# A change to a kernel

A Trainium2 kernel in raw Bass. Each change is traced through the code before it is run; then its result is given, and at the end why.

## The inputs

From the reference program:

~~~python
kernel_name = 'mk_flamingo_gated_d1_seqx_r8_1fc653'
~~~

The reference program's inputs, by name, type and shape:

~~~text
x: float32 [8, 256, 128]
ctx_512: float32 [8, 256, 64]
g_xattn: float32 [1]
g_ffn: float32 [1]
L0_xattn_Wk: float32 [128, 128]
L0_xattn_bk: float32 [128]
L0_xattn_Wq: float32 [128, 128]
L0_xattn_bq: float32 [128]
L0_xattn_Wv: float32 [128, 128]
L0_xattn_bv: float32 [128]
L0_xattn_Wck: float32 [64, 128]
L0_xattn_bck: float32 [128]
L0_xattn_Wcq: float32 [128, 128]
L0_xattn_bcq: float32 [128]
L0_xattn_Wcv: float32 [64, 128]
L0_xattn_bcv: float32 [128]
L0_xattn_Wp: float32 [128, 128]
L0_xattn_bp: float32 [128]
L0_ffn_router_weight: float32 [16, 128]
L0_ffn_router_bias: float32 [16]
L0_ffn_w_gate: float32 [16, 64, 128]
L0_ffn_w_up: float32 [16, 64, 128]
L0_ffn_w_down: float32 [16, 128, 64]
~~~

## The kernel

This version passes the check below. Parts that the changes do not touch are left out, as marked.

~~~python
import concourse.bass as bass
from concourse import mybir
from contextlib import ExitStack
FP32 = mybir.dt.float32
BF16 = mybir.dt.bfloat16
ALU = mybir.AluOpType
ACT = mybir.ActivationFunctionType
AX = mybir.AxisListType
B, T, C, CC, H, E, I = 8, 256, 128, 64, 16, 16, 64
D = C // H
NQ = T // 128
SCALE = D ** -0.5
EPS = 1e-5
# ... lines 14 to 18 left out
PARTS = 3
BLOCK = PARTS * D
STACK = PARTS * BLOCK
SHIFT_ROW = STACK
ROW_TOKENS = 3
ROWS = 48
MASKED = STACK + 1 + ROWS
AT = (2.0 ** 40, 2.0 ** -12, 2.0 ** -64)
FROM = (2.0 ** -70, 2.0 ** -18, 2.0 ** 34)
LATER = 2.0 ** 92
VW = 32
SUM_COL = D
CROSS, SELF = 0, 1
NB = E * I // 128
SLOTS = 3
NX = 3
# ... lines 35 to 44 left out
NC2 = len(S2_CHUNKS)
# ... lines 46 to 50 left out
CROSS_C1 = len(S1_CHUNKS)
S1_CHUNKS += [(SELF, 0, 4 * g, 4, 128) for g in range(4)] + [(SELF, 1, 2 * g, 2, 256) for g in range(8)]
NC1 = len(S1_CHUNKS)
# ... lines 54 to 59 stand in the diff
ORDERS = {
    'pe': '''
# ... lines 62 to 113 left out
        down:6:1 down:6:2 down:6:3 down:6:4 down:6:5 down:6:6 down:6:7 ga:7 combT:7 up:7 sprd:7 ga:7:1 up:7:1 sprd:7:1
# ... lines 115 to 122 stand in the diff
        v_e:2 exp_e:1:1 xnT_e:3 exp_e:1:2 exp_e:1:3 proj_e:3 exp_e:1:4 exp_e:1:5 proj_e:3:1 exp_e:1:6 sh_e:1:1
# ... lines 124 to 149 left out
        rt:6 exp_e:7:22 exp_e:7:23 exp_e:7:24 exp_e:7:25 exp_e:7:26 exp_e:7:27 combT_e:6 pv_e:7:1 tanh:6 tanh:6:1
# ... lines 151 to 157 stand in the diff
        tmax:1:10 tmax:1:11 tmax:1:12 tmax:1:13 tmax:1:14 tmax:1:15 tmax:1:16 tmax:1:17 tmax:1:18 tmax:1:19 m:0
# ... lines 159 to 183 left out
        tup:5:3 route:6 route:6:1 route:6:2 route:6:3 m:7 route:6:4 route:6:5 out:5 swish:6 m:7:1 tup:6 swish:6:1
# ... lines 185 to 191 stand in the diff
        yadd:3 sp3:6 rstd1:7 fhc:2 sp1:6:1 sp3:6:1 xn1:7 fhc:2:1 xres:5 rstd2:3 xn2:3 fhc:2:2 fhc:2:3 sp1:7 sp3:7
        yadd:4 fhc:3 sp1:7:1 fhc:3:1 rstd2:4 xn2:4 fhc:3:2 fhc:3:3 sp3:7:1 yadd:5 xres:6 fhc:4 fhc:4:1 rstd2:5 fhc:4:2
# ... lines 194 to 202 stand in the diff
        kst:6 pd0:6:1 pd1:6:1 pd2:6:1 kst:6:1 shd:5:1 qst:6:1 pd0:7 cout:3 pd1:7 pd2:7 cin:3 shd:6 kst:7 st:2 qst:7
# ... lines 204 to 208 left out
        what, b, n = (word.split(":") + ["0"])[:3]
        yield what, int(b), int(n)
MISC = ("xnT", "proj", "vproj", "shift", "y", "yT", "wp", "xn2T", "logits", "combT")
EARLY = 3
MISC_USES = [word for word in order("pe") if word[0] in MISC and not (word[0] == "proj" and word[1] < EARLY)]
def misc_number(what, b, n=0):
    return MISC_USES.index((what, b, n))
def build(nc, x, ctxT, w_model, w_ctx, cols, rows, w_pairs, w_down_in, out):
    stack = ExitStack()
    with stack:
        def sb(name, shape, dt=FP32):
            return stack.enter_context(nc.sbuf_tensor(name, shape, dt))
        def sem(name):
            return stack.enter_context(nc.semaphore(name))
        w_model_sb = sb("w_model_sb", [C, 5 * C + E])
# ... lines 224 to 230 left out
        cols_sb = sb("cols_sb", [C, 6])
        bias_q = sb("bias_q", [C, 2])
# ... lines 233 to 235 left out
        bp_row = sb("bp_row", [128, C])
# ... lines 237 to 245 stand in the diff
        xn = sb("xn", [128, NQ, C])
        xnT = sb("xnT", [C, T])
        proj = sb("proj", [C, 2, 2 * T])
        rest = sb("rest", [C, 2, 2 * T])
        part = sb("part", [C, 2, PARTS, 2 * T], BF16)
# ... lines 251 to 258 stand in the diff
        y_self = sb("y_self", [128, NQ, C])
# ... lines 260 to 263 left out
        stats2, mean2, rstd2 = sb("stats2", [128, NQ, 6]), sb("mean2", [128, NQ, 2]), sb("rstd2", [128, NQ])
# ... lines 265 to 271 left out
        r_ein, r_eout = sb("r_ein", [128, NQ, 20]), sb("r_eout", [128, NQ, 20])
# ... lines 273 to 279 stand in the diff
        f_h = sb("f_h", [128, NB, T])
        y_out = sb("y_out", [128, NQ, C])
        q_scr = nc.dram_tensor("q_scr", (2, 2, PARTS, D, H, T), BF16).ap()
        k_scr = nc.dram_tensor("k_scr", (2, 2, D, PARTS, H, T), BF16).ap()
        c_scr = nc.dram_tensor("c_scr", (E, T), FP32).ap()
        bank = [stack.enter_context(nc.psum_tensor(f"bank{n}", [128, 512], FP32)) for n in range(8)]
        max_bank, exp_bank, pv_bank, gate_bank, up_bank, misc = bank[0:2], bank[2:4], bank[4], bank[5], bank[6], bank[7]
# ... lines 287 to 306 stand in the diff
        exp_scores, exp_done = sem("exp_scores"), sem("exp_done")
        pv_done, pv_copied = sem("pv_done"), sem("pv_copied")
        y_step, y_added = sem("y_step"), sem("y_added")
        proj_ready = [sem("proj_ready_cross"), sem("proj_ready_self")]
# ... lines 311 to 317 stand in the diff
        expert_step, spread_ready, spread_done = sem("expert_step"), sem("spread_ready"), sem("spread_done")
        gates_ready, out_made = sem("gates_ready"), sem("out_made")
        ups_ready, ups_free, down_done = sem("ups_ready"), sem("ups_free"), sem("down_done")
        f_tanh_done, f_gate_done, f_hc_done = sem("f_tanh_done"), sem("f_gate_done"), sem("f_hc_done")
        stored = sem("stored")
        block = stack.enter_context(nc.Block())
        def ge(eng, s, v):
            if v > 0:
                eng.wait_ge(s, v)
        def misc_evacuated(eng, what, b, n=0):
            if b >= 0:
                eng.wait_ge(misc_free, misc_number(what, b, n) + 1)
        def misc_filled(eng, what, b, n=0):
# ... lines 331 to 427 stand in the diff
                for e2 in range(2):
                    src = c_scr.rearrange("(j e) t -> e j t", e=2)[e2].partition_broadcast(I)
                    sp.dma_start(comb[e2 * I:(e2 + 1) * I, :, :], src).then_inc(comb_in, 16)
            def store_out(b):
                sp.wait_ge(out_made, b + 1)
                sp.dma_start(out[b].rearrange("(n p) c -> p n c", p=128), y_out[:, :, :]).then_inc(stored, 16)
            for what, b, n in order("sp"):
                if what == "load":
                    load_x(b)
                elif what == "w":
# ... lines 438 to 453 stand in the diff
                    load_stack(sp, b, n, 1)
# ... lines 455 to 460 left out
                elif what == "st":
# ... lines 462 to 469 stand in the diff
            nc.gpsimd.memset(ident[:, :], 0.0).then_inc(const_step, 1)
# ... lines 471 to 505 stand in the diff
                    last = nc.gpsimd.tensor_scalar(dst[:, n, :], src[:, n, :], mv[:, n, 0:1], rs[:, n:n + 1], ALU.subtract, ALU.mult)
                last.then_inc(done, 1)
            def residual(b):
# ... lines 509 to 512 left out
                nc.gpsimd.tensor_tensor(x_res[:, b % 2], x_in[:, b % NX],
                                        bp_row[:, :].unsqueeze(1).broadcast_to([128, NQ, C]), ALU.add).then_inc(res_done, 1)
# ... lines 515 to 518 left out
            def mark_experts():
                for kind in (CROSS, SELF):
                    pool.wait_ge(split[kind], B * PARTS)
                at = expert_of.rearrange("e (f u) -> e f u", u=I)
                nc.gpsimd.memset(at, 1.0).then_inc(expert_step, 1)
                pool.wait_ge(expert_step, 1)
                nc.gpsimd.affine_select(out=at, in_=at, compare_op=ALU.is_equal, fill=0.0, base=0,
                                        pattern=[[1, E], [0, I]], channel_multiplier=-1).then_inc(expert_step, 1)
            def combine(b, j):
# ... lines 528 to 531 left out
                    pool.wait_ge(comb_in, b * 32 + 32)
# ... lines 533 to 545 stand in the diff
                elif what == "xres":
# ... lines 547 to 551 left out
                elif what == "yadd":
# ... lines 553 to 559 stand in the diff
                elif what == "marks":
# ... lines 561 to 564 left out
        def _(act):
            act.wait_ge(w_rows, 16)
            nc.scalar.activation(gate[:, 0:2], gates, ACT.Tanh).then_inc(gate_made, 1)
            def project(b, kind):
                src, done = (misc, misc_free) if b >= EARLY else ((gate_bank, up_bank)[kind], proj_free[kind])
                if b < EARLY:
                    act.wait_ge(proj_ready[kind], b + 1)
# ... lines 572 to 588 stand in the diff
                act.wait_ge(v_cleared, b % 2 + 1)
# ... lines 590 to 593 left out
                last.then_inc(misc_free, 1)
            def shift(b, n):
                kind = n % 2
                misc_filled(act, "shift", b, n)
                if b > 0:
# ... lines 599 to 606 stand in the diff
                if seq >= NP:
# ... lines 608 to 610 left out
            def evacuate_pv(b, kind):
                act.wait_ge(pv_done, b * 8 + 4 * kind + 4)
                misc_filled(act, "y", b - 1, kind)
                nc.scalar.activation(y_raw[:, kind, :], pv_bank[:, :], ACT.Copy).then_inc(pv_copied, 1)
# ... lines 615 to 628 left out
            for what, b, n in order("act"):
                if what == "xnT_e":
                    misc_filled(act, "xnT", b)
                    misc_filled(act, "vproj", b - 1)
                    nc.scalar.activation(xnT[:, :], misc[:, 0:T], ACT.Copy).then_inc(misc_free, 1)
# ... lines 634 to 637 left out
                elif what == "v_e":
# ... lines 639 to 650 stand in the diff
                    evacuate_pv(b, n)
                elif what == "yT_e":
                    transposed_y(b)
                elif what == "xn2T_e":
# ... lines 655 to 658 left out
                    nc.scalar.activation(xn2T[:, :], misc[:, 0:T], ACT.Copy).then_inc(misc_free, 1)
                elif what == "rt":
                    misc_filled(act, "logits", b)
                    ge(act, comb_done, b)
                    nc.scalar.activation(r_tanh[:, :, :], misc[:, 0:NQ * E].rearrange("p (n e) -> p n e", n=NQ), ACT.Tanh,
                                         scale=0.5).then_inc(misc_free, 1)
# ... lines 665 to 671 stand in the diff
                    tanh(b, n)
        @block.tensor
        def _(pe):
# ... lines 675 to 688 stand in the diff
                for n in range(nh):
# ... lines 690 to 698 left out
            def exp_chunk(b, s):
                kind, kt, h0, nh, q0 = S2_CHUNKS[s]
# ... lines 701 to 719 left out
            def weigh_values(b, p):
# ... lines 721 to 727 left out
                for odd in range(2):
                    for kt in range(NQ):
                        for n in range(4):
# ... lines 731 to 733 left out
                            nh, q0 = S2_CHUNKS[chunk][3:]
# ... lines 735 to 739 left out
            def transposes(src):
                for n in range(NQ):
                    last = pe.transpose(misc[:, n * 128:(n + 1) * 128], src[:, n, :], ident[:, :])
# ... lines 743 to 758 stand in the diff
                if what == "xnT":
                    pe.wait_ge(xn_done, b + 1)
                    last = transposes(xn)
# ... lines 762 to 767 stand in the diff
                        last = pe.matmul(misc[:, T + m * 128:T + (m + 1) * 128], ctx_in[:, b % NX, m * 128:(m + 1) * 128], w_cv,
                                         start=True, stop=True)
# ... lines 770 to 778 stand in the diff
                        for p in range(2):
# ... lines 780 to 791 left out
                elif what == "logits":
                    misc_evacuated(pe, "xn2T", b)
                    for m in range(NQ):
# ... lines 795 to 802 stand in the diff
                    e0 = (2 * j + n) * 128
                    last = pe.matmul(bank_of[:, n * T:(n + 1) * T], w[:, e0:e0 + 128], xn2T[:, :], start=True, stop=True)
                return last
            def gates_of(b, j):
                if j == 0:
                    misc_evacuated(pe, "xn2T", b)
                    if b == 0:
# ... lines 810 to 821 stand in the diff
                if j == 0:
# ... lines 823 to 829 left out
            def spread_weights(b, j):
                if j == 0:
                    misc_evacuated(pe, "combT", b)
                    pe.wait_ge(expert_step, 2)
# ... lines 834 to 840 stand in the diff
                if what == "max":
# ... lines 842 to 859 left out
        def _(dve):
            nc.vector.memset(w_ctx_sb[CC:C, :], 0.0).then_inc(ctx_padded, 1)
            nc.vector.memset(ctx_in[CC:C, :, :], 0.0).then_inc(ctx_padded, 1)
# ... lines 863 to 865 left out
            nc.vector.memset(r_big[:, :], -PAD)
# ... lines 867 to 874 stand in the diff
            def stats(src, st, mv, b, step, done):
                for n in range(NQ):
                    nc.vector.bn_stats(st[:, n, :], src[:, n, :]).then_inc(step, 1)
                dve.wait_ge(step, NQ * (b + 1))
                for n in range(NQ):
                    last = nc.vector.bn_aggr(mv[:, n, :], st[:, n, :])
                last.then_inc(done, 1)
            def take_max(b, k):
                kind, qt, h0, nh, keys = S1_CHUNKS[k]
# ... lines 884 to 890 stand in the diff
                v = misc[:, :].rearrange("p (a v) -> p a v", v=VW // 2)
                nc.vector.reciprocal(recip[:, :].unsqueeze(2), v[:, :, SUM_COL:SUM_COL + 1]).then_inc(y_step, 1)
# ... lines 893 to 977 left out
            for what, b, n in order("dve"):
# ... lines 979 to 984 left out
                elif what == "xnv2":
                    misc_filled(dve, "xn2T", b - 1)
# ... lines 987 to 992 stand in the diff
# ... lines 993 to 1048 left out
~~~

## The check

Each version is built for the chip and then run in the instruction-level simulator with its race detector on. The run must end, and the outputs must be finite and agree with the reference within bounds. A version can fail by a data race, a semaphore race, a deadlock, NaN or inf, wrong values, a read of memory that it has not written, or a refusal by the build. The simulator fills memory that was never written with NaN and refuses most reads of bytes that still belong to an earlier tile. The race detector takes semaphore waits and drains, with what follows from them, as order. Queue order serves between TensorE's matmuls and transposes, except in the row-tile case below; on another engine it does not order a compute instruction's write after an earlier compute instruction's read, whatever the distance. It also counts as data races, when nothing orders them, two engines on one PSUM bank and 32-partition quadrant, reads included; two matmuls from different row tiles of one tiling mode into one bank and quadrant; and two Pool instructions in which different Q7 cores both read or both write the same 16 partitions, the cores being counted from each operand's start partition. A wait on an engine's compute instruction covers its earlier compute instructions. Most reads of SBUF or PSUM bytes last written under another tensor's name are refused, padding included.

## Change 1, to the kernel above

~~~diff
--- before.py
+++ after.py
@@ -54,6 +54,7 @@
 LAST_OF_KIND1 = (CROSS_C1, NC1)
 LAST_OF_KIND2 = (CROSS_C2, NC2)
 STACK_DMAS = (1 + PARTS, 2 + PARTS)
+FIRST_COPIES = 2 * PARTS
 GP = NB // 2
 ROUTE_STEPS = 16
 ROUTE_WORDS = (0, 3, 6, 9, 12, 14, 16)
@@ -115,8 +116,8 @@
         ga:7:2 up:7:2 sprd:7:2 ga:7:3 sprd:7:3 up:7:3 down:7 down:7:1 down:7:2 down:7:3 down:7:4 down:7:5 down:7:6
         down:7:7''',
     'act': '''
-        xnT_e:0 proj_e:0 part0:0 pd0:0 proj_e:0:1 v_e:0 part0:0:1 qh:0 pd0:0:1 xnT_e:1 proj_e:1 part0:1 qh:0:1
-        proj_e:1:1 qst:0:1 part0:1:1 v_e:1 xnT_e:2 proj_e:2:1 sh_e:0 proj_e:2 sh_e:0:2 exp_e:0 exp_e:0:1 part0:2
+        xnT_e:0 proj_e:0 fk:0 proj_e:0:1 fk:0:1 fk:0:2 v_e:0 fk:0:3 fk:0:4 fk:0:5 xnT_e:1 proj_e:1 part0:1
+        proj_e:1:1 part0:1:1 v_e:1 xnT_e:2 proj_e:2:1 sh_e:0 proj_e:2 sh_e:0:2 exp_e:0 exp_e:0:1 part0:2
         exp_e:0:2 exp_e:0:3 exp_e:0:4 exp_e:0:5 exp_e:0:6 exp_e:0:7 exp_e:0:8 exp_e:0:9 sh_e:0:1 exp_e:0:10 exp_e:0:11
         exp_e:0:12 exp_e:0:13 exp_e:0:14 exp_e:0:15 exp_e:0:16 exp_e:0:17 part0:2:1 exp_e:0:18 exp_e:0:19 exp_e:0:20
         exp_e:0:21 exp_e:0:22 exp_e:0:23 pv_e:0 exp_e:0:24 exp_e:0:25 sh_e:1 exp_e:0:26 exp_e:0:27 pv_e:0:1 exp_e:1
@@ -151,7 +152,7 @@
         yT_e:7 tanh:6:2 tanh:6:3 xn2T_e:7 rt:7 tanh:7 combT_e:7 tanh:7:1 sprd_e:7 sprd_e:7:1 tanh:7:2 sprd_e:7:2
         tanh:7:3 sprd_e:7:3''',
     'dve': '''
-        stats1:0 xnv:0 scale:0 stats1:1 sp1:0 sp3:0 stats1:2 tmax:0 stats1:3 tmax:0:1 tmax:0:2 tmax:0:3 tmax:0:4
+        stats1:0 xnv:0 scale:0 gate:0 stats1:1 tri:0 tri:0:1 sp1:0 sp3:0 sp1:0:1 sp3:0:1 stats1:2 tri:0:2 tri:0:3 tri:0:4 tri:0:5 tmax:0 stats1:3 tmax:0:1 tmax:0:2 tmax:0:3 tmax:0:4
         tmax:0:5 tmax:0:6 sp1:1 tmax:0:7 tmax:0:8 tmax:0:9 tmax:0:10 sp3:1 tmax:0:11 tmax:0:12 tmax:0:13 tmax:0:14
         tmax:0:15 tmax:0:16 tmax:0:17 tmax:0:18 tmax:0:19 tmax:0:20 tmax:0:21 tmax:0:22 tmax:0:23 tmax:0:24 tmax:0:25
         tmax:0:26 tmax:0:27 tmax:1 tmax:1:1 tmax:1:2 tmax:1:3 tmax:1:4 tmax:1:5 tmax:1:6 tmax:1:7 tmax:1:8 tmax:1:9
@@ -185,7 +186,7 @@
         tup:6:1 x1:7 stats2:7 swish:6:2 tup:6:2 xnv2:7 swish:6:3 tup:6:3 route:7 route:7:1 route:7:2 route:7:3 out:6
         route:7:4 route:7:5 swish:7 tup:7 swish:7:1 tup:7:1 swish:7:2 tup:7:2 swish:7:3 tup:7:3 out:7''',
     'pool': '''
-        rstd1:0 more:0 xres:0 rstd1:1 vclear:0 xn1:1 sp1:0:1 sp3:0:1 rstd1:2 xn1:2 vclear:0:1 sp1:1:1 sp3:1:1 sp1:2
+        masks:0 rstd1:0 rows:0 xres:0 rstd1:1 xn1:1 vclear:0 rstd1:2 xn1:2 vclear:0:1 sp1:1:1 sp3:1:1 sp1:2
         sp3:2 xres:1 rstd1:3 sp1:2:1 xn1:3 sp3:2:1 yadd:0 sp1:3 sp3:3 rstd2:0 xn2:0 rstd1:4 xres:2 sp1:3:1 sp3:3:1
         xn1:4 sp1:4 yadd:1 sp3:4 rstd1:5 sp1:4:1 fhc:0 fhc:0:1 fhc:0:2 rstd2:1 xn2:1 sp3:4:1 xres:3 xn1:5 fhc:0:3
         sp1:5 sp3:5 yadd:2 sp1:5:1 sp3:5:1 fhc:1 fhc:1:1 rstd2:2 xn2:2 fhc:1:2 rstd1:6 fhc:1:3 xres:4 xn1:6 sp1:6
@@ -194,9 +195,9 @@
         xn2:5 fhc:4:3 yadd:6 rstd2:6 xn2:6 marks:7 fhc:5 fhc:5:1 fhc:5:2 fhc:5:3 xres:7 yadd:7 rstd2:7 fhc:6 fhc:6:1
         fhc:6:2 fhc:6:3 fhc:7 fhc:7:1 fhc:7:2 fhc:7:3''',
     'sp': '''
-        load:0 w:0 load:1 load:2 ones:0 pd1:0 pd2:0 load:3 kh:0 pd1:0:1 pd2:0:1 kh:0:1 pd0:1 kst:0:1 tri:0 shd:0 pd2:1
-        pd1:1 pd1:1:1 pd0:1:1 pd2:1:1 shd:0:2 qst:1 kst:1 qst:1:1 shd:0:1 pd2:2 kst:1:1 tri:0:1 pd1:2 pd0:2 pd1:2:1
-        pd0:2:1 pd2:2:1 shd:1 qst:2 kst:2 qst:2:1 tri:0:2 shd:1:1 kst:2:1 load:4 experts:0 pd0:3 shd:2 pd1:3 pd2:3
+        load:0 w:0 load:1 load:2 ones:0 fq:0 fq:0:1 fq:0:2 load:3 fq:0:3 fq:0:4 fq:0:5 pd0:1 pd2:1 pd1:1 shd:0
+        pd1:1:1 pd0:1:1 pd2:1:1 shd:0:2 qst:1 kst:1 qst:1:1 shd:0:1 pd2:2 kst:1:1 pd1:2 pd0:2 pd1:2:1
+        pd0:2:1 pd2:2:1 shd:1 qst:2 kst:2 qst:2:1 shd:1:1 kst:2:1 load:4 experts:0 pd0:3 shd:2 pd1:3 pd2:3
         pd0:3:1 load:5 kst:3 qst:3 pd2:3:1 pd1:3:1 shd:2:1 kst:3:1 cout:0 qst:3:1 cin:0 pd0:4 pd2:4 pd1:4 shd:3 kst:4
         qst:4 pd2:4:1 load:6 pd1:4:1 pd0:4:1 kst:4:1 shd:3:1 qst:4:1 cout:1 pd0:5 pd1:5 pd2:5 cin:1 pd0:5:1 st:0 shd:4
         pd2:5:1 qst:5 kst:5 pd1:5:1 qst:5:1 shd:4:1 kst:5:1 cout:2 load:7 cin:2 pd0:6 pd1:6 pd2:6 shd:5 st:1 qst:6
@@ -237,9 +238,9 @@
         gate = sb("gate", [128, 3])
         minus_half = sb("minus_half", [128, NQ])
         ident = sb("ident", [128, 128])
-        tri_q, tri_k = (sb(n, [ROWS, 128 + ROWS * ROW_TOKENS], BF16) for n in ("tri_q", "tri_k"))
+        tri_q, tri_k = (sb(n, [128, 128 + ROWS * ROW_TOKENS], BF16) for n in ("tri_q", "tri_k"))
         zero_row = sb("zero_row", [H, T], BF16)
-        ones_row = sb("ones_row", [2 * H, T], BF16)
+        ones_row = sb("ones_row", [H, T], BF16)
         x_in = sb("x_in", [128, NX, NQ, C])
         ctx_in = sb("ctx_in", [C, NX, T])
         stats1, mean1, rstd1 = sb("stats1", [128, NQ, 6]), sb("mean1", [128, NQ, 2]), sb("rstd1", [128, NQ])
@@ -251,8 +252,8 @@
         q_stack = sb("q_stack", [128, SLOTS, 2, H, T], BF16)
         k_stack = sb("k_stack", [128, SLOTS, 2, H, T], BF16)
         v_ext = sb("v_ext", [128, 2, 2, NQ * H // 2, 3, VW // 2])
-        row_max = sb("row_max", [128, 2, NQ, H])
-        shiftT = sb("shiftT", [H, 2, T], BF16)
+        row_max = sb("row_max", [128, 2, H, NQ])
+        shiftT = sb("shiftT", [NQ * H, 2, 128], BF16)
         probs = sb("probs", [128, NP, 512])
         y_raw = sb("y_raw", [128, 2, 512])
         recip = sb("recip", [128, NQ * H])
@@ -273,7 +274,7 @@
         r_e8, r_etop = sb("r_e8", [128, NQ, 8]), sb("r_etop", [128, NQ, 8])
         r_sel, r_w = sb("r_sel", [128, NQ, E + 1]), sb("r_w", [128, NQ, E])
         r_sum = sb("r_sum", [128, NQ])
-        combT = sb("combT", [E, T])
+        combT = sb("combT", [NQ * E, T])
         expert_of = rest[0:E].rearrange("e k x -> e (k x)")
         comb = sb("comb", [128, NB, T])
         f_tanh, f_gate = sb("f_tanh", [128, 2 * T]), sb("f_gate", [128, 2 * T])
@@ -287,20 +288,21 @@
         spread_bank = (*max_bank, *exp_bank)
         w_first, w_rows, w_experts = sem("w_first"), sem("w_rows"), sem("w_experts")
         ones_in = sem("ones_in")
-        const_step, const_made = sem("const_step"), sem("const_made")
-        tri_step, tri_in = sem("tri_step"), [sem(f"tri_in{s}") for s in range(SLOTS)]
+        const_step, const_made, rows_made = sem("const_step"), sem("const_made"), sem("rows_made")
+        tri_step, tri_made = sem("tri_step"), sem("tri_made")
+        masks_in = [sem(f"masks_in{s}") for s in range(SLOTS)]
         v_clear_step, v_cleared = sem("v_clear_step"), sem("v_cleared")
         scaled, gate_made = sem("scaled"), sem("gate_made")
-        x_loaded = [sem(f"x_loaded{n}") for n in range(NX)]
+        x_loaded, ctx_loaded = ([sem(f"{what}_loaded{n}") for n in range(NX)] for what in ("x", "ctx"))
         ctx_padded = sem("ctx_padded")
         stats_done, stats_step = sem("stats_done"), sem("stats_step")
-        rstd_done, rstd_step = sem("rstd_done"), sem("rstd_step")
+        rstd_done = sem("rstd_done")
         xn_done = sem("xn_done")
         split = [sem("split_cross"), sem("split_self")]
         rest_done = [sem("rest_cross"), sem("rest_self")]
         part_out = [[sem(f"part{n}_out_{kind}") for n in range(PARTS)] for kind in ("cross", "self")]
         stack_in = [[sem(f"stack_in{s}_cross"), sem(f"stack_in{s}_self")] for s in range(SLOTS)]
-        first_heads_in, first_shift_in = sem("first_heads_in"), sem("first_shift_in")
+        first_shift_in = sem("first_shift_in")
         res_done = sem("res_done")
         max_scores, max_taken = sem("max_scores"), sem("max_taken")
         shift_in = [[sem(f"shift_in{s}_cross"), sem(f"shift_in{s}_self")] for s in range(2)]
@@ -311,7 +313,7 @@
         proj_free = [sem("proj_free_cross"), sem("proj_free_self")]
         misc_ready, misc_free = sem("misc_ready"), sem("misc_free")
         stats2_done, stats2_step = sem("stats2_done"), sem("stats2_step")
-        rstd2_done, rstd2_step = sem("rstd2_done"), sem("rstd2_step")
+        rstd2_done = sem("rstd2_done")
         xn2_done = sem("xn2_done")
         route_step, comb_done = sem("route_step"), sem("comb_done")
         comb_stored, comb_in = sem("comb_stored"), sem("comb_in")
@@ -331,97 +333,114 @@
             if b >= 0:
                 eng.wait_ge(misc_ready, misc_number(what, b, n) + 1)
         def x_here(eng, b):
-            eng.wait_ge(x_loaded[b % NX], 32 * (b // NX) + 32)
+            eng.wait_ge(x_loaded[b % NX], 16 * (b // NX) + 16)
+        def ctx_here(eng, b):
+            eng.wait_ge(ctx_loaded[b % NX], 16 * (b // NX) + 16)
         def last_shift(b, kind):
             return 2 if b == 0 and kind == CROSS else kind
+        def stores_of_part(b):
+            return 16 * FIRST_COPIES + 32 * b if b >= 0 else 0
         def stack_here(eng, b, kind):
-            if b == 0 and kind == CROSS:
-                eng.wait_ge(first_heads_in, 64)
-            if b >= 0:
-                eng.wait_ge(stack_in[b % SLOTS][kind], STACK_DMAS[kind] * 16 * (b // SLOTS + 1))
+            if b == 0:
+                for n in range(PARTS):
+                    eng.wait_ge(part_out[kind][n], stores_of_part(0))
+            elif b > 0:
+                loads, uses = STACK_DMAS[kind], b // SLOTS + (b % SLOTS > 0)
+                without_zeros = kind == SELF and b % SLOTS > 0
+                eng.wait_ge(stack_in[b % SLOTS][kind], 16 * (loads * uses - without_zeros))
+        def first_rest(eng, kind):
+            src = (gate_bank, up_bank)[kind]
+            for at, bias in ((0, bias_q[:, 1 - kind:2 - kind]), (T, cols_sb[:, 3 - kind:4 - kind])):
+                last = eng.scalar_tensor_tensor(out=rest[:, kind, at:at + T], in0=src[:, at:at + T], scalar=bias,
+                                                in1=part[:, kind, 0, at:at + T], op0=ALU.add, op1=ALU.subtract)
+            last.then_inc(rest_done[kind], 1)
         def split_step(eng, b, kind, n):
             src, rem, prt = proj[:, kind, :], rest[:, kind, :], part[:, kind]
             if n == 1:
                 eng.wait_ge(split[kind], b * PARTS + 1)
-                eng.tensor_tensor(rem, src, prt[:, 0, :], ALU.subtract).then_inc(rest_done[kind], 1)
+                if b == 0:
+                    first_rest(eng, kind)
+                else:
+                    eng.tensor_tensor(rem, src, prt[:, 0, :], ALU.subtract).then_inc(rest_done[kind], 1)
                 eng.wait_ge(rest_done[kind], b + 1)
-                ge(eng, part_out[kind][1], 32 * b)
+                ge(eng, part_out[kind][1], stores_of_part(b - 1))
                 eng.tensor_scalar(prt[:, 1, :], rem, 1.0, None, ALU.mult).then_inc(split[kind], 1)
             else:
                 eng.wait_ge(split[kind], b * PARTS + 2)
-                ge(eng, part_out[kind][2], 32 * b)
+                ge(eng, part_out[kind][2], stores_of_part(b - 1))
                 eng.tensor_tensor(prt[:, 2, :], rem, prt[:, 1, :], ALU.subtract).then_inc(split[kind], 1)
         def store_part(eng, b, kind, n):
             eng.wait_ge(split[kind], b * PARTS + n + 1)
-            if n == 0:
+            if n == 0 and b > 2:
                 stack_here(eng, b - 2, kind)
             q, k = part[:, kind, n, 0:T], part[:, kind, n, T:2 * T]
             eng.dma_start(q_scr[b % 2, kind, n].rearrange("d h x -> (d h) x"), q).then_inc(part_out[kind][n], 16)
             eng.dma_start(k_scr[b % 2, kind, :, n], k).then_inc(part_out[kind][n], 16)
-        def load_rows(eng, qk, b, kind, heads, signal):
-            src = (q_scr, k_scr)[qk][b % 2, kind].rearrange("p r h x -> (p r) h x")[:, heads].rearrange("r h x -> r (h x)")
+        def copy_first(eng, qk, kind, n):
+            eng.wait_ge(split[kind], n + 1)
+            if kind == SELF:
+                eng.wait_ge(masks_in[0], 2)
+            src = part[:, kind, n, qk * T:(qk + 1) * T]
+            for i in range(PARTS):
+                if qk == 0:
+                    to = q_stack[n * BLOCK + i:(n + 1) * BLOCK:PARTS, 0, kind]
+                else:
+                    to = k_stack[i * BLOCK + n:(i + 1) * BLOCK:PARTS, 0, kind]
+                eng.dma_start(to, src).then_inc(part_out[kind][n], 16)
+        def load_stack(eng, b, kind, qk):
+            for n in range(PARTS):
+                eng.wait_ge(part_out[kind][n], stores_of_part(b))
+            ge(eng, exp_scores, (b - SLOTS) * NC2 + LAST_OF_KIND2[kind])
+            if kind == SELF and b < SLOTS:
+                eng.wait_ge(masks_in[b], 2)
+            src = (q_scr, k_scr)[qk][b % 2, kind].rearrange("p r h x -> (p r) h x").rearrange("r h x -> r (h x)")
+            here = stack_in[b % SLOTS][kind]
             if qk == 0:
                 src = src.unsqueeze(1).broadcast_to([BLOCK, PARTS, src.shape[1]])
-                eng.dma_start(q_stack[0:STACK, b % SLOTS, kind, heads], src).then_inc(signal, 16)
+                eng.dma_start(q_stack[0:STACK, b % SLOTS, kind], src).then_inc(here, 16)
+                if kind == SELF and b >= SLOTS:
+                    eng.dma_start(q_stack[SHIFT_ROW:SHIFT_ROW + 1, b % SLOTS, SELF], zero_row[:, :]).then_inc(here, 16)
             else:
                 for i in range(PARTS):
-                    eng.dma_start(k_stack[i * BLOCK:(i + 1) * BLOCK, b % SLOTS, kind, heads], src).then_inc(signal, 16)
-        def load_stack(eng, b, kind, qk):
-            for n in range(PARTS):
-                eng.wait_ge(part_out[kind][n], 32 * b + 32)
-            ge(eng, exp_scores, (b - SLOTS) * NC2 + LAST_OF_KIND2[kind])
-            load_rows(eng, qk, b, kind, slice(0, H), stack_in[b % SLOTS][kind])
-            if kind == SELF and qk == 0:
-                if b == 0:
-                    eng.wait_ge(const_step, 4)
-                eng.dma_start(q_stack[SHIFT_ROW:SHIFT_ROW + 1, b % SLOTS, SELF], zero_row[:, :]).then_inc(stack_in[b % SLOTS][SELF], 16)
-        def load_first(eng, qk, half):
-            for n in range(PARTS):
-                eng.wait_ge(part_out[CROSS][n], 32)
-            heads = slice(half * H // 2, (half + 1) * H // 2)
-            load_rows(eng, qk, 0, CROSS, heads, stack_in[0][CROSS] if half else first_heads_in)
+                    eng.dma_start(k_stack[i * BLOCK:(i + 1) * BLOCK, b % SLOTS, kind], src).then_inc(here, 16)
+        def place_masks(eng, qk, s):
+            eng.wait_ge(tri_made, 2)
+            st, tri = ((q_stack, tri_q), (k_stack, tri_k))[qk]
+            eng.tensor_copy(st[64:128, s, SELF], tri[64:128, 0:T].unsqueeze(1).broadcast_to([64, H, T])).then_inc(masks_in[s], 1)
         @block.sync
         def _(sp):
             def load_x(b):
                 misc_filled(sp, "vproj", b - NX)
                 ge(sp, xn_done, b - NX + 1)
                 ge(sp, res_done, b - NX + 1)
-                s = x_loaded[b % NX]
-                sp.dma_start(x_in[:, b % NX], x[b].rearrange("(n p) c -> p n c", p=128)).then_inc(s, 16)
-                sp.dma_start(ctx_in[0:CC, b % NX], ctxT[:, b]).then_inc(s, 16)
+                sp.dma_start(x_in[:, b % NX], x[b].rearrange("(n p) c -> p n c", p=128)).then_inc(x_loaded[b % NX], 16)
+                sp.dma_start(ctx_in[0:CC, b % NX], ctxT[:, b]).then_inc(ctx_loaded[b % NX], 16)
             def load_weights():
                 sp.dma_start(w_model_sb[:, :], w_model).then_inc(w_first, 16)
                 sp.dma_start(w_ctx_sb[0:CC, :], w_ctx).then_inc(w_first, 16)
                 sp.dma_start(cols_sb[:, :], cols).then_inc(w_first, 16)
                 sp.dma_start(rows_sb[:, :], rows.partition_broadcast(128)).then_inc(w_rows, 16)
             def place_constants():
-                sp.wait_ge(const_step, 4)
+                sp.wait_ge(rows_made, 2)
                 for s in range(SLOTS):
-                    sp.dma_start(k_stack[SHIFT_ROW:SHIFT_ROW + 1, s], ones_row[:, :]).then_inc(ones_in, 16)
-            def place_masks(s):
-                if s == 0:
-                    sp.wait_ge(const_made, 3)
-                else:
-                    sp.wait_ge(tri_in[0], 32)
-                for st, tri in ((q_stack, tri_q), (k_stack, tri_k)):
-                    first = tri[:, 0:T].unsqueeze(1).broadcast_to([ROWS, H, T])
-                    src = first if s == 0 else st[SHIFT_ROW + 1:MASKED, 0, SELF]
-                    sp.dma_start(st[SHIFT_ROW + 1:MASKED, s, SELF], src).then_inc(tri_in[s], 16)
+                    sp.dma_start(k_stack[SHIFT_ROW:SHIFT_ROW + 1, s, CROSS], ones_row[:, :]).then_inc(ones_in, 16)
             def load_experts():
                 sp.dma_start(w_pairs_sb[:, :, :], w_pairs).then_inc(w_experts, 16)
                 sp.dma_start(w_down[:, :, :], w_down_in).then_inc(w_experts, 16)
             def set_shift(b, n):
                 kind = n % 2
                 misc_evacuated(sp, "shift", b, n)
+                heads, signal = slice(0, H), shift_in[b % 2][kind]
                 if b == 0 and kind == CROSS:
                     heads = slice(H // 2 * (n // 2), H // 2 * (n // 2 + 1))
-                    sp.dma_start(q_stack[SHIFT_ROW:SHIFT_ROW + 1, 0, CROSS, heads], shiftT[heads, CROSS, :]).then_inc(shift_in[0][CROSS] if n else first_shift_in, 16)
-                    return
-                sp.dma_start(q_stack[SHIFT_ROW:SHIFT_ROW + 1, b % SLOTS, kind], shiftT[:, kind, :]).then_inc(shift_in[b % 2][kind], 16)
+                    signal = signal if n else first_shift_in
+                rows_out = (heads.stop - heads.start) * NQ
+                to = q_stack[SHIFT_ROW:SHIFT_ROW + 1, b % SLOTS, kind, heads].rearrange("o h (m x) -> o (h m) x", m=NQ)
+                sp.dma_start(to, shiftT[0:rows_out, kind, :]).then_inc(signal, 16)
             def store_comb(b):
                 misc_evacuated(sp, "combT", b)
                 ge(sp, comb_in, 32 * b)
-                sp.dma_start(c_scr, combT[:, :]).then_inc(comb_stored, 16)
+                sp.dma_start(c_scr.rearrange("e (m x) -> m e x", m=NQ), combT[:, 0:128]).then_inc(comb_stored, 16)
             def spread_comb(b):
                 sp.wait_ge(comb_stored, 16 * b + 16)
                 ge(sp, f_hc_done, GP * b)
@@ -438,16 +457,14 @@
                     load_weights()
                 elif what == "ones":
                     place_constants()
-                elif what == "tri":
-                    place_masks(n)
                 elif what == "experts":
                     load_experts()
                 elif what in ("pd0", "pd1", "pd2"):
                     store_part(sp, b, n, int(what[2]))
-                elif what == "qh":
-                    load_first(sp, 0, n)
-                elif what == "kh":
-                    load_first(sp, 1, n)
+                elif what == "fq":
+                    copy_first(sp, 0, n // PARTS, n % PARTS)
+                elif what == "fk":
+                    copy_first(sp, 1, n // PARTS, n % PARTS)
                 elif what == "qst":
                     load_stack(sp, b, n, 0)
                 elif what == "kst":
@@ -462,8 +479,6 @@
                     store_out(b)
             sp.wait_ge(stored, 16 * B)
             sp.wait_ge(ones_in, 16 * SLOTS)
-            for s in range(SLOTS):
-                sp.wait_ge(tri_in[s], 32)
         @block.gpsimd
         def _(pool):
             nc.gpsimd.memset(minus_half[:, :], -0.5).then_inc(const_step, 1)
@@ -471,35 +486,37 @@
             pool.wait_ge(const_step, 2)
             nc.gpsimd.affine_select(out=ident[:, :], in_=ident[:, :], compare_op=ALU.not_equal, fill=1.0, base=0,
                                     pattern=[[-1, 128]], channel_multiplier=1).then_inc(const_made, 1)
-            def more_constants():
-                pool.wait_ge(xn_done, 1)
-                nc.gpsimd.memset(ones_row[:, :], 1.0).then_inc(const_step, 1)
-                nc.gpsimd.memset(zero_row[:, :], 0.0).then_inc(const_step, 1)
-                at_q, at_k = (a[:, 128:].rearrange("p (r c) -> p r c", c=ROW_TOKENS) for a in (tri_q, tri_k))
+            def rows_of_constants():
+                nc.gpsimd.memset(ones_row[:, :], 1.0).then_inc(rows_made, 1)
+                nc.gpsimd.memset(zero_row[:, :], 0.0).then_inc(rows_made, 1)
+            def make_masks():
+                first = 64
+                at_q, at_k = (a[first:128, 128:].rearrange("p (r c) -> p r c", c=ROW_TOKENS) for a in (tri_q, tri_k))
                 for c in range(ROW_TOKENS):
                     nc.gpsimd.memset(at_q[:, :, c:c + 1], -AT[c]).then_inc(const_step, 1)
                     nc.gpsimd.memset(at_k[:, :, c:c + 1], FROM[c]).then_inc(const_step, 1)
-                pool.wait_ge(const_step, 4 + 2 * ROW_TOKENS)
-                earlier = dict(pattern=[[1, ROWS], [0, ROW_TOKENS]], channel_multiplier=-1)
-                nc.gpsimd.affine_select(out=at_k, in_=at_k, compare_op=ALU.is_equal, fill=0.0, base=0, **earlier).then_inc(tri_step, 1)
-                nc.gpsimd.affine_select(out=at_q, in_=at_q, compare_op=ALU.is_ge, fill=-LATER, base=0, **earlier).then_inc(tri_step, 1)
+                pool.wait_ge(const_step, 2 + 2 * ROW_TOKENS)
+                row = SHIFT_ROW + 1 - first
+                earlier = dict(base=row, pattern=[[1, ROWS], [0, ROW_TOKENS]], channel_multiplier=-1)
+                nc.gpsimd.affine_select(out=at_k, in_=at_k, compare_op=ALU.is_equal, fill=0.0, **earlier).then_inc(tri_step, 1)
+                nc.gpsimd.affine_select(out=at_q, in_=at_q, compare_op=ALU.is_ge, fill=-LATER, **earlier).then_inc(tri_step, 1)
                 pool.wait_ge(tri_step, 2)
-                nc.gpsimd.affine_select(out=at_q, in_=at_q, compare_op=ALU.is_ge, fill=0.0, base=0,
+                nc.gpsimd.affine_select(out=at_k, in_=at_k, compare_op=ALU.not_equal, fill=1.0, base=1 - row,
+                                        pattern=[[0, ROWS], [0, ROW_TOKENS]], channel_multiplier=1).then_inc(tri_step, 1)
+                nc.gpsimd.affine_select(out=at_q, in_=at_q, compare_op=ALU.is_ge, fill=0.0, base=-row,
                                         pattern=[[-1, ROWS], [0, ROW_TOKENS]], channel_multiplier=1).then_inc(tri_step, 1)
-                pool.wait_ge(tri_step, 3)
+                pool.wait_ge(tri_step, 4)
                 for tri in (tri_q, tri_k):
-                    nc.gpsimd.tensor_copy(tri[:, 0:128], tri[:, 128:256]).then_inc(const_made, 1)
+                    nc.gpsimd.tensor_copy(tri[first:128, 0:128], tri[first:128, 128:256]).then_inc(tri_made, 1)
             def clear_values(parity):
                 pool.wait_ge(split[CROSS], PARTS)
                 v = v_ext[:, parity].rearrange("p k n e v -> p (k n) e v")
                 nc.gpsimd.memset(v, 0.0).then_inc(v_clear_step, 1)
                 pool.wait_ge(v_clear_step, parity + 1)
                 nc.gpsimd.memset(v[:, :, 0:3:2, SUM_COL:SUM_COL + 1], 1.0).then_inc(v_cleared, 1)
-            def rstd(mv, rs, b, ready, step, done):
+            def rstd(mv, rs, b, ready, done):
                 pool.wait_ge(ready, b + 1)
-                nc.gpsimd.tensor_scalar(rs[:, :], mv[:, :, 1], EPS, None, ALU.add).then_inc(step, 1)
-                pool.wait_ge(step, b + 1)
-                nc.gpsimd.tensor_tensor(rs[:, :], rs[:, :], minus_half[:, :], ALU.pow).then_inc(done, 1)
+                nc.gpsimd.tensor_scalar(rs[:, :], mv[:, :, 1], EPS, -0.5, ALU.add, ALU.pow).then_inc(done, 1)
             def normalise(src, mv, rs, dst, b, ready, done):
                 pool.wait_ge(ready, b + 1)
                 for n in range(NQ):
@@ -533,13 +550,15 @@
                 at = f_h[:, 2 * j:2 * j + 2, :]
                 nc.gpsimd.tensor_tensor(at, at, comb[:, 2 * j:2 * j + 2, :], ALU.mult).then_inc(f_hc_done, 1)
             for what, b, n in order("pool"):
-                if what == "more":
-                    more_constants()
+                if what == "masks":
+                    make_masks()
+                elif what == "rows":
+                    rows_of_constants()
                 elif what == "vclear":
                     clear_values(n)
                 elif what == "rstd1":
                     ge(pool, xn_done, b)
-                    rstd(mean1, rstd1, b, stats_done, rstd_step, rstd_done)
+                    rstd(mean1, rstd1, b, stats_done, rstd_done)
                 elif what == "xn1":
                     misc_filled(pool, "xnT", b - 1)
                     normalise(x_in[:, b % NX], mean1, rstd1, xn, b, rstd_done, xn_done)
@@ -553,7 +572,7 @@
                     add_kinds(b)
                 elif what == "rstd2":
                     ge(pool, xn2_done, b)
-                    rstd(mean2, rstd2, b, stats2_done, rstd2_step, rstd2_done)
+                    rstd(mean2, rstd2, b, stats2_done, rstd2_done)
                 elif what == "xn2":
                     misc_filled(pool, "xn2T", b - 1)
                     normalise(x1[:, b % 2], mean2, rstd2, xn2, b, rstd2_done, xn2_done)
@@ -572,17 +591,21 @@
                 else:
                     misc_filled(act, "proj", b, kind)
                 if b == 0 and kind == 0:
-                    act.wait_ge(scaled, 1)
+                    act.wait_ge(scaled, 2)
                 ge(act, split[kind], b * PARTS)
-                nc.scalar.activation(proj[:, kind, 0:T], src[:, 0:T], ACT.Identity, bias=bias_q[:, 1 - kind:2 - kind], scale=SCALE)
-                nc.scalar.activation(proj[:, kind, T:2 * T], src[:, T:2 * T], ACT.Identity,
-                                     bias=cols_sb[:, 3 - kind:4 - kind]).then_inc(done, 1)
+                to = part[:, kind, 0] if b == 0 else proj[:, kind]
+                nc.scalar.activation(to[:, 0:T], src[:, 0:T], ACT.Identity, bias=bias_q[:, 1 - kind:2 - kind])
+                last = nc.scalar.activation(to[:, T:2 * T], src[:, T:2 * T], ACT.Identity, bias=cols_sb[:, 3 - kind:4 - kind])
+                if b == 0:
+                    last.then_inc(split[kind], 1)
+                else:
+                    last.then_inc(done, 1)
             def first_part(b, kind):
                 if b < EARLY:
-                    act.wait_ge(proj_free[kind], b + 1)
+                    act.wait_ge(proj_free[kind], b)
                 else:
                     misc_evacuated(act, "proj", b, kind)
-                ge(act, part_out[kind][0], 32 * b)
+                act.wait_ge(part_out[kind][0], stores_of_part(b - 1))
                 nc.scalar.activation(part[:, kind, 0, :], proj[:, kind, :], ACT.Copy).then_inc(split[kind], 1)
             def values(b):
                 misc_filled(act, "vproj", b)
@@ -599,8 +622,8 @@
                     act.wait_ge(shift_in[(b - 1) % 2][kind], 16 * ((b - 1) // 2) + 16)
                 if n == 2:
                     act.wait_ge(first_shift_in, 16)
-                heads = H // 2 if b == 0 and n == 0 else H
-                nc.scalar.activation(shiftT[0:heads, kind, :], misc[0:heads, 0:T], ACT.Copy, scale=-1.0).then_inc(misc_free, 1)
+                rows_out = NQ * (H // 2 if b == 0 and kind == CROSS else H)
+                nc.scalar.activation(shiftT[0:rows_out, kind, :], misc[0:rows_out, 0:128], ACT.Copy, scale=-1.0).then_inc(misc_free, 1)
             def exponentials(b, s):
                 seq = b * NC2 + s
                 act.wait_ge(exp_scores, seq + 1)
@@ -639,12 +662,10 @@
                     values(b)
                 elif what == "sh_e":
                     shift(b, n)
-                elif what == "pd0":
-                    store_part(act, b, n, 0)
-                elif what == "qh":
-                    load_first(act, 0, n)
-                elif what == "qst":
-                    load_stack(act, b, n, 0)
+                elif what == "fq":
+                    copy_first(act, 0, n // PARTS, n % PARTS)
+                elif what == "fk":
+                    copy_first(act, 1, n // PARTS, n % PARTS)
                 elif what == "exp_e":
                     exponentials(b, n)
                 elif what == "pv_e":
@@ -665,7 +686,10 @@
                 elif what == "combT_e":
                     misc_filled(act, "combT", b)
                     ge(act, comb_stored, 16 * b)
-                    nc.scalar.activation(combT[:, :], misc[0:E, 0:T], ACT.Copy).then_inc(misc_free, 1)
+                    if b < B - 1:
+                        nc.scalar.activation(combT[:, 0:128], misc[0:NQ * E, 0:128], ACT.Copy).then_inc(misc_free, 1)
+                    else:
+                        nc.scalar.activation(combT[0:E, :], misc[0:E, 0:T], ACT.Copy).then_inc(misc_free, 1)
                 elif what == "sprd_e":
                     spread_out(b, n)
                 elif what == "tanh":
@@ -675,14 +699,8 @@
             pe.wait_ge(const_made, 1)
             def max_chunk(b, k):
                 kind, qt, h0, nh, keys = S1_CHUNKS[k]
-                if b == 0 and k == 0:
-                    pe.wait_ge(first_heads_in, 64)
-                elif k in (0, CROSS_C1) or (b == 0 and k == CROSS_C1 // 2):
+                if k in (0, CROSS_C1):
                     stack_here(pe, b, kind)
-                if b == 0 and k == CROSS_C1:
-                    pe.wait_ge(ones_in, 16 * SLOTS)
-                if b < SLOTS and k == CROSS_C1:
-                    pe.wait_ge(tri_in[b], 32)
                 ge(pe, max_taken, b * NC1 + k - 1)
                 s = b % SLOTS
                 ps = max_bank[k % 2][:, :].rearrange("p (h k) -> p h k", h=nh)
@@ -743,16 +761,18 @@
                 return last
             def project(b, n, to):
                 if b == 0 and n == 0:
-                    pe.wait_ge(w_first, 48)
+                    pe.wait_ge(scaled, 1)
                     pe.wait_ge(ctx_padded, 2)
                 misc_evacuated(pe, "xnT", b)
-                x_here(pe, b)
+                ctx_here(pe, b)
                 pe.matmul(to[:, 0:T], (w_cq, w_q)[n], xnT[:, :], start=True, stop=True)
                 if n == CROSS:
                     return pe.matmul(to[:, T:2 * T], w_ck, ctx_in[:, b % NX, :], start=True, stop=True)
                 return pe.matmul(to[:, T:2 * T], w_k, xnT[:, :], start=True, stop=True)
             def project_early(b, n):
-                ge(pe, proj_free[n], b)
+                if b == 1:
+                    pe.wait_ge(rest_done[n], 1)
+                ge(pe, proj_free[n], b - 1)
                 project(b, n, (gate_bank, up_bank)[n]).then_inc(proj_ready[n], 1)
             def misc_use(what, b, n):
                 ge(pe, misc_free, misc_number(what, b, n))
@@ -762,6 +782,9 @@
                 elif what == "proj":
                     last = project(b, n, misc)
                 elif what == "vproj":
+                    if b == 0:
+                        pe.wait_ge(w_first, 48)
+                    ctx_here(pe, b)
                     for m in range(NQ):
                         pe.matmul(misc[:, m * 128:(m + 1) * 128], xnT[:, m * 128:(m + 1) * 128], w_v, start=True, stop=True)
                     for m in range(NQ):
@@ -770,9 +793,11 @@
                 elif what == "shift":
                     half = b == 0 and n == 0
                     pe.wait_ge(max_taken, b * NC1 + (CROSS_C1 // 2 if half else LAST_OF_KIND1[n % 2]))
-                    heads = H // 2 if half else H
-                    for m in range(NQ):
-                        last = pe.transpose(misc[0:heads, m * 128:(m + 1) * 128], row_max[:, n % 2, m, 0:heads], ident[:, :])
+                    heads = slice(0, H)
+                    if b == 0 and n % 2 == CROSS:
+                        heads = slice(H // 2 * (n // 2), H // 2 * (n // 2 + 1))
+                    rows_out = (heads.stop - heads.start) * NQ
+                    last = pe.transpose(misc[0:rows_out, 0:128], row_max[:, n % 2, heads, :].rearrange("p h m -> p (h m)"), ident[:, :])
                 elif what == "y":
                     pe.wait_ge(pv_copied, b * 2 + n + 1)
                     for qt in range(NQ):
@@ -795,8 +820,11 @@
                         last = pe.matmul(misc[:, m * E:(m + 1) * E], xn2T[:, m * 128:(m + 1) * 128], w_router, start=True, stop=True)
                 elif what == "combT":
                     pe.wait_ge(comb_done, b + 1)
-                    for m in range(NQ):
-                        last = pe.transpose(misc[0:E, m * 128:(m + 1) * 128], r_w[:, m, :], ident[:, :])
+                    if b < B - 1:
+                        last = pe.transpose(misc[0:NQ * E, 0:128], r_w[:, :, :].rearrange("p m e -> p (m e)"), ident[:, :])
+                    else:
+                        for m in range(NQ):
+                            last = pe.transpose(misc[0:E, m * 128:(m + 1) * 128], r_w[:, m, :], ident[:, :])
                 last.then_inc(misc_ready, 1)
             def hidden(b, j, bank_of, w):
                 for n in range(2):
@@ -810,12 +838,12 @@
                         pe.wait_ge(w_experts, 32)
                     ge(pe, out_made, b)
                     if b == 0:
-                        pe.wait_ge(proj_free[CROSS], EARLY)
+                        pe.wait_ge(proj_free[CROSS], EARLY - 1)
                 ge(pe, f_gate_done, b * GP + j)
                 hidden(b, j, gate_bank, w_gate).then_inc(gates_ready, 1)
             def ups_of(b, j):
                 if b == 0 and j == 0:
-                    pe.wait_ge(proj_free[SELF], EARLY)
+                    pe.wait_ge(proj_free[SELF], EARLY - 1)
                 ge(pe, ups_free, b * GP + j)
                 hidden(b, j, up_bank, w_up).then_inc(ups_ready, 1)
             def down(b, j):
@@ -834,7 +862,7 @@
                     pe.wait_ge(max_taken, B * NC1)
                     pe.wait_ge(exp_done, B * NC2)
                 for n in range(2):
-                    last = pe.matmul(spread_bank[j][:, n * T:(n + 1) * T], expert_of[:, (2 * j + n) * 128:(2 * j + n + 1) * 128], combT[:, :],
+                    last = pe.matmul(spread_bank[j][:, n * T:(n + 1) * T], expert_of[:, (2 * j + n) * 128:(2 * j + n + 1) * 128], combT[0:E, :],
                                      start=True, stop=True)
                 last.then_inc(spread_ready, 1)
             for what, b, n in order("pe"):
@@ -867,8 +895,10 @@
             nc.vector.memset(r_sel[:, :, E:E + 1], 1e-20)
             def scale_constants():
                 dve.wait_ge(w_first, 48)
+                nc.vector.tensor_scalar(w_model_sb[:, 0:2 * C], w_model_sb[:, 0:2 * C], SCALE, None, ALU.mult).then_inc(scaled, 1)
                 nc.vector.tensor_scalar(bias_q[:, :], cols_sb[:, 0:2], SCALE, None, ALU.mult)
                 nc.vector.tensor_tensor(bias_v[:, :], cols_sb[:, 4:5], cols_sb[:, 5:6], ALU.add).then_inc(scaled, 1)
+            def gate_constants():
                 dve.wait_ge(gate_made, 1)
                 nc.vector.tensor_scalar(gate[:, 2:3], gate[:, 1:2], ROUTED_SCALE / 2, None, ALU.mult).then_inc(gate_made, 1)
                 nc.vector.tensor_scalar(bp_row[:, :], rows_sb[:, 0:C], gate[:, 0:1], None, ALU.mult).then_inc(gate_made, 1)
@@ -884,7 +914,7 @@
                 dve.wait_ge(max_scores, b * NC1 + k + 1)
                 if k in (0, CROSS_C1):
                     misc_filled(dve, "shift", b - 1, last_shift(b - 1, kind))
-                nc.vector.tensor_reduce(row_max[:, kind, qt, h0:h0 + nh], max_bank[k % 2][:, :].rearrange("p (h k) -> p h k", h=nh),
+                nc.vector.tensor_reduce(row_max[:, kind, h0:h0 + nh, qt], max_bank[k % 2][:, :].rearrange("p (h k) -> p h k", h=nh),
                                         AX.X, ALU.max).then_inc(max_taken, 1)
             def merge(b, kind):
                 misc_filled(dve, "y", b, kind)
@@ -987,6 +1017,10 @@
                     normalise(x1[:, b % 2], mean2, rstd2, xn2, b, rstd2_done, xn2_done)
                 elif what == "scale":
                     scale_constants()
+                elif what == "gate":
+                    gate_constants()
+                elif what == "tri":
+                    place_masks(nc.vector, n % 2, n // 2)
                 elif what == "sp1":
                     split_step(nc.vector, b, n, 1)
                 elif what == "sp3":
~~~

### Trace

1. Hunks in order.
- `FIRST_COPIES = 6`.
- The act, dve, pool and sp orders gain `fk`, `fq`, `gate`, `tri`, `masks`, `rows`. Batch 0 splitting moves to dve.
- `tri_q`/`tri_k` get 128 partitions, `ones_row` 16, `row_max` becomes [128,2,H,NQ], `shiftT` [32,2,128], `combT` [32,T].
- Semaphores: `rows_made`, `tri_made`, `masks_in`, `ctx_loaded` are new; `tri_in`, `rstd_step`, `rstd2_step`, `first_heads_in` go.
- Helpers: `stack_here`, `first_rest`, `copy_first`, `load_stack`, `place_masks`, `set_shift`, `store_comb`.
- Pool: `make_masks` on partitions 64..127; `rstd` fused.
- act/PE: batch 0 projection goes straight to `part`; shift and combT use one transpose; `proj_free` counts drop by one; waits on `ones_in` and `tri_in` go from `max_chunk`.
- dve: `scale_constants` scales the weights.

2. Stack geometry. D=8, BLOCK=24, STACK=72, SHIFT_ROW=72, MASKED=121. For q, `load_stack` puts scratch row n*8+d, copy i at n*24+3d+i. `copy_first` writes `n * BLOCK + i` with step 3: 8 rows, the same places. For k, scratch row 3d+n goes to i*24+3d+n, equal to `i * BLOCK + n` with step 3. The partition step is in dim 0. Values land alike.

3. Counts of `part_out`. For batch 0, three q and three k copies per part give 6*16=96, as `stores_of_part(0)`. Batch 1 adds 32. Can batch 1 stores meet the wait for 96 early? No: `first_part` and both branches of `split_step` wait for 96 before batch 1 parts are written.

4. `stack_in`. Self at b=1: uses 1, 5-1=4 DMAs (one q, three k, no zero row). b=3: 5. b=4: 10-1=9. b=6: 10. b=7: 15-1=14. Cross: 4 at b=1 and b=3, 8 at b=4. All match what is issued. At b=2, `store_part` reuses scratch slot 0, which batch 0 never touched, so `b > 2` is enough.

5. Mask contents, local partition p=0..63, row=9. `at_k` keeps FROM where 9-p+r=0, then gets 1.0 at p=8, partition 72. `at_q` keeps -AT where r>=p-9, takes -LATER otherwise, and becomes 0 where p-9-r<0, so p=8 is all 0. This reproduces the old masks, the ones row and the zero row. Rows 64..71 are overwritten later; `copy_first` and `load_stack` wait `masks_in` 2 first. Each slot's two copies on dve follow `tri_made` 2.

6. Batch 0 projection. act waits `scaled` 2, writes `part`, increments `split` to 1. dve's `first_rest` waits `split` 1 before reading the same PSUM bank, so the two readers do not meet. `bias_q` was written before `scaled` 2, and act's `split` follows that wait. The stt has one PSUM input, which VectorE allows. PE waits `rest_done` 1 before refilling for b=1, then `proj_free` 1 for b=2; the final `EARLY - 1` = 2 matches batches 1 and 2.

7. Deadlock? act reaches `fk:0:1`, needing `sp1:0` on dve. dve first does `gate:0` (needs `gate_made` 1, act's first op) and `tri:0` (needs pool's first item). `v_e:0` needs `vclear:0`, which needs `split` 3 from dve. `load:3` on sp needs `vproj:0`, `xn_done` 1 and `res_done` 1, none behind `fq:0:3`. No cycle appears in the printed lines.

8. Shift. b=0 cross: n=0 heads 0..7, n=2 heads 8..15, 16 rows each; self: 32 rows. `row_max` h-major transposes to rows (h m), and the destination `(h m) x` agrees. act at n=2 waits `first_shift_in` before reusing `shiftT`. combT: rows (m e) into `m e x`; b=7 keeps the old form and `combT[0:E, :]`. These close.

9. `ones_in`: its wait left `max_chunk`. Self ones now come from the masks, but cross exponentials read DMA'd row 72. Whether `exp_chunk` waits is in lines left out, so nothing is concluded.

10. Pool neighbours. Does the new start partition 64 matter? Before the change the printed Pool operands all start at partition 0, so partitions 64..79 belong to core 4. Now the queue holds `nc.gpsimd.affine_select(out=ident[:, :], ...)`, start 0, incrementing `const_made`. Next comes `nc.gpsimd.memset(at_q[:, :, c:c + 1], -AT[c])`, start 64. Counted from its start, core 0 writes 64..79 in the memset, while core 4 writes 64..79 in the select. The last wait before both is `const_step` 2; nothing on pool waits `const_made` 1. The bytes differ, but the check names the same 16 partitions, not the same bytes, and counts even two reads.

11. Does something else order them? The Trainium skill's GPSIMD reference says consecutive Pool instructions are no barrier between the Q7 cores and asks for a wait on the producer's semaphore. The next wait, `const_step` 8, comes after the six memsets. A wait covers earlier instructions, but it is too late for the first pair.

12. The other edge: the two `tensor_copy` into `tri[first:128, 0:128]` increment `tri_made`, and `rstd1:0` follows with only `stats_done` 1, start 0. Core 0's write of 64..79 again meets core 4's write with no wait on `tri_made`. The dve chain to `stats_done` does not pass through it, since `stats1:0` precedes `tri:0`.

13. The fused `rstd` drops a step with its semaphore; the arithmetic is (var+eps)^-0.5 as before. Removed `x_loaded` halves: PE uses `ctx_here` for ctx, and 16 per load matches.

14. Weighing: data layout, counts and masks all agree. The standing fault is the unordered Pool pair with start partitions 0 and 64, present on every schedule and met at kernel start. What remains uncertain is whether the detector wants overlapping bytes too; as worded, it does not. The unseen `ones_in` wait is secondary. A data race is forecast.

Verdict before the run: it fails with a data race (chance of passing: 45 in 100).

### Result

The version was refused by the build.

~~~text
AssertionError: tensor_scalar on nc.gpsimd: op0=add and op1=pow must each be one of bypass, add, subtract, mult, max, min, is_equal, is_gt, is_ge, is_le, is_lt, the Pool engine's TENSOR_SCALAR op set (neuron-cc: NCC_IXCG966 "Instruction engine check failed (Pool)"; a bit-vector op pair is a Vector-engine-only form there, NCC_IBIR766). not_equal and the bit-vector ops run on nc.vector.tensor_scalar; divide, pow, mod and abs_max on neither engine's tensor_scalar
  line 1080, in kernel: build(nc, *args, out)
  line 482, in build: @block.gpsimd
  line 561, in _: rstd(mean1, rstd1, b, stats_done, rstd_done)
  line 519, in rstd: nc.gpsimd.tensor_scalar(rs[:, :], mv[:, :, 1], EPS, -0.5, ALU.add, ALU.pow).then_inc(done, 1)
~~~

## Trying a fix

The build refuses `nc.gpsimd.tensor_scalar(rs[:, :], mv[:, :, 1], EPS, -0.5, ALU.add, ALU.pow)`. The message names `op0=add` and `op1=pow`; `pow` is outside the Pool set for that instruction, and neither engine's `tensor_scalar` takes it. The change fused the old add and `tensor_tensor` power in `rstd`, used by `rstd1` and `rstd2`. A repair can restore the unfused pair, with a wait or an explicit drain between them because the power reads what the add wrote; `minus_half` is still made. Moving the work to VectorE would meet the same refusal. Separately, steps 10 to 12 hold under the stated check: operands from partition 64 next to operands from partition 0 put cores 0 and 4 on partitions 64 to 79. Waits on `const_made` 1 and `tri_made` 2 at the two edges of `make_masks` close that, before the build's refusal stops hiding it.

~~~diff
--- before.py
+++ after.py
@@ -297,5 +297,5 @@
         ctx_padded = sem("ctx_padded")
         stats_done, stats_step = sem("stats_done"), sem("stats_step")
-        rstd_done = sem("rstd_done")
+        rstd_done, rstd_step = sem("rstd_done"), sem("rstd_step")
         xn_done = sem("xn_done")
         split = [sem("split_cross"), sem("split_self")]
@@ -314,5 +314,5 @@
         misc_ready, misc_free = sem("misc_ready"), sem("misc_free")
         stats2_done, stats2_step = sem("stats2_done"), sem("stats2_step")
-        rstd2_done = sem("rstd2_done")
+        rstd2_done, rstd2_step = sem("rstd2_done"), sem("rstd2_step")
         xn2_done = sem("xn2_done")
         route_step, comb_done = sem("route_step"), sem("comb_done")
@@ -492,4 +492,5 @@
             def make_masks():
                 first = 64
+                pool.wait_ge(const_made, 1)
                 at_q, at_k = (a[first:128, 128:].rearrange("p (r c) -> p r c", c=ROW_TOKENS) for a in (tri_q, tri_k))
                 for c in range(ROW_TOKENS):
@@ -509,4 +510,5 @@
                 for tri in (tri_q, tri_k):
                     nc.gpsimd.tensor_copy(tri[first:128, 0:128], tri[first:128, 128:256]).then_inc(tri_made, 1)
+                pool.wait_ge(tri_made, 2)
             def clear_values(parity):
                 pool.wait_ge(split[CROSS], PARTS)
@@ -515,7 +517,9 @@
                 pool.wait_ge(v_clear_step, parity + 1)
                 nc.gpsimd.memset(v[:, :, 0:3:2, SUM_COL:SUM_COL + 1], 1.0).then_inc(v_cleared, 1)
-            def rstd(mv, rs, b, ready, done):
+            def rstd(mv, rs, b, ready, step, done):
                 pool.wait_ge(ready, b + 1)
-                nc.gpsimd.tensor_scalar(rs[:, :], mv[:, :, 1], EPS, -0.5, ALU.add, ALU.pow).then_inc(done, 1)
+                nc.gpsimd.tensor_scalar(rs[:, :], mv[:, :, 1], EPS, None, ALU.add).then_inc(step, 1)
+                pool.wait_ge(step, b + 1)
+                nc.gpsimd.tensor_tensor(rs[:, :], rs[:, :], minus_half[:, :], ALU.pow).then_inc(done, 1)
             def normalise(src, mv, rs, dst, b, ready, done):
                 pool.wait_ge(ready, b + 1)
@@ -559,5 +563,5 @@
                 elif what == "rstd1":
                     ge(pool, xn_done, b)
-                    rstd(mean1, rstd1, b, stats_done, rstd_done)
+                    rstd(mean1, rstd1, b, stats_done, rstd_step, rstd_done)
                 elif what == "xn1":
                     misc_filled(pool, "xnT", b - 1)
@@ -573,5 +577,5 @@
                 elif what == "rstd2":
                     ge(pool, xn2_done, b)
-                    rstd(mean2, rstd2, b, stats2_done, rstd2_done)
+                    rstd(mean2, rstd2, b, stats2_done, rstd2_step, rstd2_done)
                 elif what == "xn2":
                     misc_filled(pool, "xn2T", b - 1)
~~~

The restored pair built before the change. Each step semaphore rises once per batch, so `b + 1` is its count, and `done` still rises once. The added waits count increments that earlier Pool instructions supply, so they add no cycle. The remaining risk is another fault that the refusal hid, such as the `ones_in` wait taken out of `max_chunk`, or one in the left-out lines. The other printed counts agree, so a pass is somewhat more likely. Chance of passing: 74 in 100.

The patched version passed the check.

The run confirms that the patched version builds and passes the check; it was not run on a chip. The unfused pair removes the refused instruction and gives up the fused `rstd`, a small part of the change. The waits on `const_made` 1 and `tri_made` 2 were never tried alone: no run showed the race, and their need rests on the stated rule. The printed code shows no other place to mend.

## Why change 1 failed

The rule that decides the case comes from the message; it concerns which operations one instruction accepts, not whether its arithmetic is right. Before the change, `rstd` was protected by giving `pow` to `tensor_tensor` with `minus_half` and leaving only the add to `tensor_scalar`, with a semaphore wait between the two.

On a chip. The build refuses this version, so no program exists and nothing reaches a chip.

The trace in hindsight. Step 13 passed over the fault, though the arithmetic it states is right. It saw "The fused `rstd` drops a step with its semaphore", checked only that the arithmetic was equal, and did not ask whether `pow`, which the base kernel gave to Pool's `tensor_tensor`, is also accepted as `op1` of its `tensor_scalar`. The printed code held a warning. The base kernel already used `tensor_scalar` with a second operation in `normalise`, yet for this power it kept a constant tensor `minus_half`, a second instruction and a wait. The changed kernel still fills `minus_half`, although the printed `rstd` no longer reads it. That should have prompted a check of `pow` against the instruction's operation set.

Steps 10 to 12 named a Pool race between operands starting at partitions 0 and 64. No run reached it, because the build refused first, so step 14 forecast the wrong kind of failure. Under the check's wording the race stands, and the patched version closes both pairs with waits. Recounting the `part_out` and `stack_in` values in steps 3 and 4 confirms them.

To carry over. When a change fuses two instructions into one `tensor_scalar`, on Pool or on VectorE, check each of `op0` and `op1` against that instruction's own operation set on that engine, even if the same operation was accepted in `tensor_tensor`. A constant tensor left without a reader is a cue that the older, longer form may have been forced.
